# A change to a kernel

A Trainium2 kernel in raw Bass. Each change is traced through the code before it is run; then its result is given, and at the end why.

## The inputs

From the reference program:

~~~python
kernel_name = 'mk_conv_seq_d2_conv_nhwc192_r4_908793'
~~~

The reference program's inputs, by name, type and shape:

~~~text
x: float32 [32, 56, 56, 48]
L0_conv_W1: float32 [16, 48]
L0_conv_b1: float32 [16]
L0_conv_W2: float32 [16, 16]
L0_conv_b2: float32 [16]
L0_conv_mask_token: float32 [8, 16]
L0_conv_Wh: float32 [2304, 16]
L0_conv_bh: float32 [2304]
L0_conv_Wd: float32 [16, 48]
L0_conv_bd: float32 [16]
L0_conv_Wu: float32 [48, 16]
L0_conv_bu: float32 [48]
L1_conv_ln1_g: float32 [48]
L1_conv_ln1_b: float32 [48]
L1_conv_w_qkv: float32 [48, 144]
L1_conv_b_qkv: float32 [144]
L1_conv_bias_table: float32 [169, 6]
L1_conv_w_proj: float32 [48, 48]
L1_conv_b_proj: float32 [48]
L1_conv_ln2_g: float32 [48]
L1_conv_ln2_b: float32 [48]
L1_conv_w_ffn1: float32 [3, 3, 48, 192]
L1_conv_bn1_scale: float32 [192]
L1_conv_bn1_shift: float32 [192]
L1_conv_w_ffn2: float32 [1, 1, 192, 48]
L1_conv_bn2_scale: float32 [48]
L1_conv_bn2_shift: float32 [48]
~~~

## The kernel

This version passes the check below. Parts that the changes do not touch are left out, as marked.

~~~python
from contextlib import ExitStack
import numpy as np
# ... lines 3 to 8 stand in the diff
B, H, W, C = 32, 56, 56, 48
D, M = 16, 8
WS, SHIFT, HEADS = 7, 3, 6
HD = C // HEADS
HID = 4 * C
N = WS * WS
NWC = W // WS
HW = H * W
SCALE = 0.17677669529663687
EPS = 1e-3
TAPS = 9
GI = 128 // D
PAIRS = GI // 2
GROUPS = B // GI
P1 = 2 * C
R1 = 8
T1 = R1 * W
C1 = H // R1
STORES = 3
BO = 64
PP = BO + C
T2 = WS * W
RC = H // WS
CHUNKS = RC * B // 2
OP = BO + C + HEADS
HN = HEADS * N
DUOS = NWC // 2
YW = W + 2
TY = WS * YW
XP = W + SHIFT
class Pack:
    def __init__(self, shapes):
        self.place, self.width = {}, 0
        for name, (rows, cols) in shapes.items():
            self.place[name] = (rows, self.width, cols)
            self.width += cols
    def at(self, tile, name):
        rows, start, cols = self.place[name]
        return tile[0:rows, start:start + cols]
    def filled(self, arrays):
        out = np.zeros((128, self.width), np.float32)
        for name, (rows, start, cols) in self.place.items():
            out[0:rows, start:start + cols] = arrays[name].reshape(rows, cols)
        return out
PACK1 = Pack({
    "w1": (P1, PAIRS * 128), "wd": (P1, PAIRS * 128), "w2": (128, 128), "mt": (128, GI * M),
    "wh": (128, 2 * TAPS * D), "bh": (D, TAPS * D), "wu": (128, PAIRS * P1),
    "b1": (128, 1), "b2": (128, 1), "bd": (128, 1), "bu": (P1, 1),
    "same_image": (GI * M, 128), "same_k": (128, 128), "image": (128, GI), "ci": (128, 2 * D),
    "spread_ci": (D, 128),
})
PACK2 = Pack({
    "wq": (PP, PP), "wk": (PP, PP), "wv": (PP, 2 * C), "wvd": (PP, PP), "wp": (PP, PP),
    "g1": (PP, 1), "be1": (PP, 1), "bq": (PP, 1), "bk": (PP, 1), "bv": (PP, 1), "bp": (PP, 1),
    "g2": (PP, 1), "be2": (PP, 1), "rel": (2 * N, HN), "masked": (2 * N, 4 * N),
    "center": (PP, PP), "mean": (PP, PP), "head": (PP, HEADS), "eps": (PP, 1),
    "couple": (2 * N, 2), "vones": (2 * N, HEADS // 2 * HEADS), "den": (OP, PP),
# ... lines 66 to 72 stand in the diff
    ctx = ExitStack()
    with ctx:
        def sb(name, shape):
            return ctx.enter_context(nc.sbuf_tensor(name, shape, F32))
        def sem(name):
            return ctx.enter_context(nc.semaphore(name))
        cw = sb("cw1", [128, PACK1.width])
        xt = [sb(f"xt{k}", [P1, PAIRS, HW]) for k in range(2)]
        hidden = sb("hidden", [128, 2, T1])
        feat = sb("feat", [128, HW])
        mask = sb("mask", [GI * M, HW])
        down = sb("down", [128, H + 2, W + 2])
        conv = sb("conv", [128, 2, T1])
        cwt = sb("cwt", [128, TAPS, GI, D])
        prod = sb("prod", [128, T1])
        part = sb("part", [128, C1])
        mwf = sb("mwf", [128, 1])
        mdiag = sb("mdiag", [128, GI])
        mrep = sb("mrep", [128, 2, GI, D])
        lmax = sb("lmax", [GI * M, 1])
        nmax = sb("nmax", [GI * M, 1])
        lsum = sb("lsum", [GI * M, 1])
        rsum = sb("rsum", [GI * M, 1])
        msel = sb("msel", [GI * M, 128])
        ps = [ctx.enter_context(nc.psum_tensor(f"pa{i}", [128, 512], F32)) for i in range(8)]
        weights_in = sem("l0_weights_in")
        x_in = [sem(f"l0_x_in{k}") for k in range(2)]
        x_out = [sem(f"l0_x_out{k}") for k in range(2)]
        pad_zero = sem("l0_pad_zero")
        w1_done, wd_done, w2_done, mt_done = sem("w1_done"), sem("wd_done"), sem("w2_done"), sem("mt_done")
        relu_done, down_done, feat_done, logit_done = sem("relu_done"), sem("down_done"), sem("feat_done"), sem("logit_done")
        lmax_done, nmax_done, exp_done, rsum_done, msel_done = (
            sem("lmax_done"), sem("nmax_done"), sem("l0_exp_done"), sem("rsum_done"), sem("msel_done"))
        msum_done, part_done, mwf_done, mdiag_done = sem("msum_done"), sem("part_done"), sem("mwf_done"), sem("mdiag_done")
        rep_done, mrep_done, cw_done, cwt_done = sem("rep_done"), sem("mrep_done"), sem("cw_done"), sem("cwt_done")
        conv_done, gelu_done, up_done, x1_done = sem("conv_done"), sem("gelu_done"), sem("up_done"), sem("x1_done")
        def w(name):
            return PACK1.at(cw, name)
# ... lines 111 to 115 left out
        def cols(c):
            return slice(c * T1, (c + 1) * T1)
        block = ctx.enter_context(nc.Block())
        @block.sync
        def _(sp):
            sp.dma_start(cw[:, :], pack).then_inc(weights_in, 16)
            def load(k, g):
                for p in range(PAIRS):
                    sp.dma_start(xt[k][:, p, :], x[bass.ds((g * PAIRS + p) * P1, P1), :]).then_inc(x_in[k], 16)
            def store(k, g):
                whole = (RC - 1) * T2
                start, wrap = SHIFT * W, SHIFT * W
                for p in range(PAIRS):
                    pair = g * PAIRS + p
                    sp.dma_start(x1s[0:RC - 1, pair, :, :].rearrange("n c t -> c n t"),
                                 xt[k][:, p, start:start + whole].rearrange("c (n t) -> c n t", n=RC - 1)).then_inc(x_out[k], 16)
                    sp.dma_start(x1s[RC - 1, pair, :, 0:T2 - wrap], xt[k][:, p, start + whole:HW]).then_inc(x_out[k], 16)
                    sp.dma_start(x1s[RC - 1, pair, :, T2 - wrap:T2], xt[k][:, p, 0:wrap]).then_inc(x_out[k], 16)
            for k in range(2):
                load(k, k)
            for g in range(GROUPS):
                k = g % 2
                sp.wait_ge(x1_done, (g + 1) * C1 * PAIRS)
                store(k, g)
                if g + 2 < GROUPS:
                    sp.wait_ge(x_out[k], (g // 2 + 1) * PAIRS * STORES * 16)
                    load(k, g + 2)
            for k in range(2):
                sp.wait_ge(x_out[k], GROUPS // 2 * PAIRS * STORES * 16)
# ... lines 145 to 148 left out
        def _(pe):
            pe.wait_ge(weights_in, 16)
            with pe.Fori(0, GROUPS // 2) as gg:
                for k in range(2):
                    g = gg * 2 + k
                    pe.wait_ge(x_in[k], gg * (PAIRS * 16) + PAIRS * 16)
                    for c in range(C1 + 2):
                        if c < C1:
                            if c >= 2:
                                pe.wait_ge(relu_done, g * C1 + c - 1)
                            for p in range(PAIRS):
                                mm = pe.matmul(ps[c % 2][:, 0:T1], w1[:, p, :], xt[k][:, p, cols(c)],
# ... lines 161 to 166 left out
                            for p in range(PAIRS):
                                mm = pe.matmul(ps[2 + c % 2][:, 0:T1], wd[:, p, :], xt[k][:, p, cols(c)],
                                               start=p == 0, stop=p == PAIRS - 1)
                            mm.then_inc(wd_done, 1)
                        if 1 <= c <= C1:
# ... lines 172 to 174 left out
                            pe.matmul(ps[4 + (c - 1) % 2][:, 0:T1], w("w2"), hidden[:, (c - 1) % 2, :],
                                      start=True, stop=True).then_inc(w2_done, 1)
                        if c >= 2:
# ... lines 178 to 180 left out
                            pe.matmul(ps[6 + c % 2][0:GI * M, 0:T1], w("mt"), feat[:, cols(c - 2)],
                                      start=True, stop=True).then_inc(mt_done, 1)
                    pe.wait_ge(msel_done, g + 1)
                    for c in range(C1):
                        if c >= 2:
                            pe.wait_ge(part_done, g * C1 + c - 1)
                        pe.matmul(ps[6 + c % 2][:, 0:T1], msel[:, :], mask[:, cols(c)],
# ... lines 188 to 196 left out
                    for c in range(C1 + 1):
                        if c < C1:
                            if c >= 2:
                                pe.wait_ge(gelu_done, g * C1 + c - 1)
                            for t in range(TAPS):
                                mm = pe.matmul(ps[c % 2][:, 0:T1], cwt[:, t, :, :].rearrange("q i c -> q (i c)"),
                                               down[:, c * R1 + t // 3:c * R1 + t // 3 + R1, t % 3:t % 3 + W],
                                               start=t == 0, stop=t == TAPS - 1)
                            mm.then_inc(conv_done, 1)
                        if c >= 1:
                            pe.wait_ge(gelu_done, g * C1 + c)
                            for p in range(PAIRS):
                                if c >= 2:
                                    pe.wait_ge(x1_done, (g * C1 + c - 2) * PAIRS + p + 1)
                                pe.matmul(ps[2 + p][0:P1, 0:T1], wu[:, p, :], conv[:, (c - 1) % 2, :],
                                          start=True, stop=True).then_inc(up_done, 1)
        @block.scalar
        def _(act):
            act.wait_ge(weights_in, 16)
            act.wait_ge(pad_zero, 1)
            with act.Fori(0, GROUPS // 2) as gg:
                for k in range(2):
                    g = gg * 2 + k
                    for c in range(C1):
# ... lines 221 to 223 left out
                        act.activation(hidden[:, c % 2, :], ps[c % 2][:, 0:T1], ACT.Relu,
                                       bias=w("b1")).then_inc(relu_done, 1)
                        act.wait_ge(wd_done, g * C1 + c + 1)
                        act.activation(down[:, 1 + c * R1:1 + (c + 1) * R1, 1:1 + W],
                                       ps[2 + c % 2][:, 0:T1].rearrange("q (r n) -> q r n", r=R1),
# ... lines 229 to 232 left out
                    for c in range(C1):
# ... lines 234 to 236 left out
                        act.activation(conv[:, c % 2, :], ps[c % 2][:, 0:T1],
                                       ACT.Gelu_apprx_sigmoid).then_inc(gelu_done, 1)
        @block.vector
        def _(dve):
            dve.wait_ge(weights_in, 16)
            with dve.Fori(0, GROUPS // 2) as gg:
                for k in range(2):
                    g = gg * 2 + k
                    for c in range(C1 + 1):
                        if c < C1:
                            dve.wait_ge(w2_done, g * C1 + c + 1)
                            dve.tensor_scalar(feat[:, cols(c)], ps[4 + c % 2][:, 0:T1], w("b2"), None,
                                              op0=ALU.add).then_inc(feat_done, 1)
                        if c >= 1:
                            dve.wait_ge(mt_done, g * C1 + c)
                            dve.tensor_copy(mask[:, cols(c - 1)], ps[6 + (c - 1) % 2][0:GI * M, 0:T1]).then_inc(logit_done, 1)
# ... lines 253 to 255 left out
                    dve.tensor_scalar(nmax[:, :], lmax[:, :], -1.0, None, op0=ALU.mult).then_inc(nmax_done, 1)
# ... lines 257 to 259 left out
                    dve.tensor_scalar(msel[:, :], w("same_image"), rsum[:, 0:1], None, op0=ALU.mult).then_inc(msel_done, 1)
                    for c in range(C1):
                        dve.wait_ge(msum_done, g * C1 + c + 1)
                        dve.wait_ge(part_done, g * C1 + c)
                        dve.tensor_tensor_reduce(out=prod[:, :], in0=ps[6 + c % 2][:, 0:T1], in1=feat[:, cols(c)],
                                                 scale=1.0, scalar=0.0, op0=ALU.mult, op1=ALU.add,
# ... lines 266 to 269 left out
                    dve.tensor_scalar(mdiag[:, :], w("image"), mwf[:, 0:1], None, op0=ALU.mult).then_inc(mdiag_done, 1)
                    dve.wait_ge(rep_done, g + 1)
                    for s in range(2):
                        dve.tensor_tensor(mrep[:, s, :, :], ps[4][:, 0:GI].unsqueeze(2).to_broadcast([128, GI, D]),
                                          ci[:, s, :].unsqueeze(1).to_broadcast([128, GI, D]),
                                          ALU.mult).then_inc(mrep_done, 1)
                    dve.wait_ge(cw_done, g + 1)
                    image = w("image")
                    for i in range(GI):
                        ins = dve.tensor_scalar(cwt[:, :, i, :], ps[5][:, 0:TAPS * D].rearrange("q (t c) -> q t c", t=TAPS),
                                                image[:, i:i + 1], None, op0=ALU.mult)
                    ins.then_inc(cwt_done, 1)
                    for c in range(C1):
                        for p in range(PAIRS):
                            dve.wait_ge(up_done, (g * C1 + c) * PAIRS + p + 1)
                            dve.scalar_tensor_tensor(out=xt[k][:, p, cols(c)], in0=ps[2 + p][0:P1, 0:T1],
                                                     scalar=w("bu"), in1=xt[k][:, p, cols(c)],
                                                     op0=ALU.add, op1=ALU.add).then_inc(x1_done, 1)
def attention(nc, x1s, pack, x2s, ys):
    ctx = ExitStack()
    with ctx:
        def sb(name, shape):
            return ctx.enter_context(nc.sbuf_tensor(name, shape, F32))
        def sem(name):
            return ctx.enter_context(nc.semaphore(name))
# ... lines 295 to 299 left out
        xres = [sb(f"xres{a}", [PP, WS, W]) for a in range(2)]
# ... lines 301 to 308 left out
        vex = [sb(f"vex{a}", [2 * N, NWC, HEADS // 2, 2 * BO]) for a in range(2)]
# ... lines 310 to 312 left out
        osb = [sb(f"osb{a}", [OP, WS, W]) for a in range(2)]
        rden = sb("rden", [PP, T2])
        odiv = sb("odiv", [PP, T2])
        xo = [sb(f"xo{a}", [PP, WS, W]) for a in range(2)]
        xc2, sq2, lnv2, rstd2 = sb("xc2", [PP, T2]), sb("sq2", [PP, T2]), sb("lnv2", [PP, T2]), sb("rstd2", [PP, T2])
        y = [sb(f"y{a}", [PP, WS, YW]) for a in range(2)]
        ps_s = [ctx.enter_context(nc.psum_tensor(f"ps_s{i}", [128, 512], F32)) for i in range(3)]
        ps_t = ctx.enter_context(nc.psum_tensor("ps_t", [128, 2, 512], F32))
        ps_o = ctx.enter_context(nc.psum_tensor("ps_o", [128, 512], F32))
        ps_m = [ctx.enter_context(nc.psum_tensor(f"ps_m{i}", [128, 512], F32)) for i in range(2)]
        weights_in, zeroed, vones_set = sem("at_weights_in"), sem("at_zeroed"), sem("vones_set")
        folded, bias_mm, biases, bp_mm, tables, pad_set = (
            sem("folded"), sem("bias_mm"), sem("biases"), sem("bp_mm"), sem("tables"), sem("pad_set"))
        x_in = [sem(f"at_x_in{a}") for a in range(2)]
        x2_out = [sem(f"x2_out{a}") for a in range(2)]
        y_out = [sem(f"y_out{a}") for a in range(2)]
        wrapped, xres_set = sem("wrapped"), sem("xres_set")
        center_mm, xc_copied, squared, var_mm, ln_done, rstd_done, h_done, h_twice = (
            sem("center_mm"), sem("xc_copied"), sem("squared"), sem("var_mm"), sem("ln_done"), sem("rstd_done"), sem("h_done"),
            sem("h_twice"))
        q_mm, q_set, k_mm, k_set, v_mm, v_set, kex_set = (
            sem("q_mm"), sem("q_set"), sem("k_mm"), sem("k_set"), sem("v_mm"), sem("v_set"), sem("kex_set"))
        o_set, den_mm, rden_set, odiv_set, proj_mm, x2_set = (
            sem("o_set"), sem("den_mm"), sem("rden_set"), sem("odiv_set"), sem("proj_mm"), sem("x2_set"))
        center2_mm, xc2_copied, squared2, var2_mm, ln2_done, rstd2_done, ymul_done, y_set = (
            sem("center2_mm"), sem("xc2_copied"), sem("squared2"), sem("var2_mm"), sem("ln2_done"), sem("rstd2_done"),
            sem("ymul_done"), sem("y_set"))
        s_mm, s_biased, max_done, shifted, exp_done, t_mm, pt_set, pv_mm = (
            sem("s_mm"), sem("s_biased"), sem("max_done"), sem("shifted"), sem("exp_done"), sem("t_mm"), sem("pt_set"), sem("pv_mm"))
        def w(name):
            return PACK2.at(cw, name)
        pairs = B // 2
        def each_chunk(body):
            split = (RC - 1) * pairs // 2
# ... lines 347 to 349 left out
            for low, start, end in ((0, 1, split), (1, split, last)):
                with body.engine.Fori(start, end) as m:
                    body(m * 2, m, 0, low)
                    body(m * 2 + 1, m, 1, low)
# ... lines 354 to 361 left out
        block = ctx.enter_context(nc.Block())
        @block.sync
        def _(sp):
            sp.dma_start(cw[:, :], pack).then_inc(weights_in, 16)
            def load(n, a):
                for i in range(2):
                    sp.dma_start(xin[a][BO * i:BO * i + C, :, 0:W],
                                 x1s[n, C * i:C * i + C, :].rearrange("c (r n) -> c r n", r=WS)).then_inc(x_in[a], 16)
            def store(n, a):
                sp.wait_ge(x2_set, n + 1)
                sp.wait_ge(y_set, n + 1)
                for i in range(2):
                    sp.dma_start(x2s[n, C * i:C * i + C, :].rearrange("c (r n) -> c r n", r=WS),
                                 xo[a][BO * i:BO * i + C, :, :]).then_inc(x2_out[a], 16)
                    sp.dma_start(ys[n, C * i:C * i + C, :].rearrange("c (r n) -> c r n", r=WS),
                                 y[a][BO * i:BO * i + C, :, :]).then_inc(y_out[a], 16)
            def load_ahead(n, a):
                sp.wait_ge(xres_set, n + 1)
                sp.wait_ge(center_mm, n + 1)
                load(n + 2, a)
            sp.wait_ge(zeroed, 1)
            load(0, 0)
            load(1, 1)
            load_ahead(0, 0)
            load_ahead(1, 1)
            with sp.Fori(1, CHUNKS // 2 - 1) as m:
# ... lines 388 to 392 left out
            for a in range(2):
                sp.wait_ge(x2_out[a], CHUNKS // 2 * 32)
                sp.wait_ge(y_out[a], CHUNKS // 2 * 32)
        @block.gpsimd
        def _(pool):
            for a in range(2):
# ... lines 399 to 402 left out
                ins = pool.memset(xin[a][:, :, :], 0.0)
            ins.then_inc(zeroed, 1)
            pool.wait_ge(zeroed, 1)
            pool.wait_ge(weights_in, 16)
            ones = w("vones").rearrange("q (j h) -> q j h", j=HEADS // 2)
            for a in range(2):
                for win in range(NWC):
                    for o in (C, BO + C):
                        ins = pool.tensor_copy(vex[a][:, win, :, o:o + HEADS], ones)
            ins.then_inc(vones_set, 1)
            def twice(n):
# ... lines 414 to 416 left out
                pool.tensor_tensor(h[:, :, 1, :].rearrange("c w (r k) -> c w r k", r=WS), windows(xc[:, :]), windows(rstd[:, :]),
                                   ALU.mult).then_inc(h_twice, 1)
            def keys(n, half, a):
                pool.wait_ge(k_set, n + 1)
                if half == 0 and at_edges(n)[0]:
                    pool.wait_ge(s_mm, n * NWC - NWC)
                for win in range(half * 4, half * 4 + 4):
                    ins = pool.tensor_tensor(kex[a][:, win, :, :],
                                             ks[:, win, :].unsqueeze(1).to_broadcast([PP, HEADS, N]),
                                             w("head").unsqueeze(2).to_broadcast([PP, HEADS, N]), ALU.mult)
                ins.then_inc(kex_set, 1)
            def divide(n, a):
# ... lines 429 to 431 left out
                pool.tensor_tensor(odiv[:, :], osb[a][0:PP, :, :].rearrange("c r n -> c (r n)"), rden[:, :],
                                   ALU.mult).then_inc(odiv_set, 1)
            def normalize2(n, m, a):
# ... lines 435 to 437 left out
                pool.tensor_tensor(y[a][:, :, 1:1 + W], xc2[:, :].rearrange("c (r n) -> c r n", r=WS),
                                   rstd2[:, :].rearrange("c (r n) -> c r n", r=WS), ALU.mult).then_inc(ymul_done, 1)
            def body(n, m, a, low):
# ... lines 441 to 460 left out
        def _(pe):
            pe.wait_ge(weights_in, 16)
            for i, name in enumerate(("wq", "wk", "wvd")):
# ... lines 464 to 481 left out
            def transposes(n, d):
# ... lines 483 to 486 left out
                for i in range(2):
                    for j in range(HEADS // 2):
                        part = slice(j * 2 * N, (j + 1) * 2 * N)
# ... lines 490 to 505 left out
            def misc(bank, lhs, rhs, signal):
                pe.matmul(ps_m[bank][0:PP, 0:T2], lhs, rhs, start=True, stop=True).then_inc(signal, 1)
# ... lines 508 to 519 left out
            def value_rows(n, half):
                if half == 0:
                    pe.wait_ge(h_twice, n + 1)
                    pe.wait_ge(k_set, n + 1)
                for i in range(4):
                    win = 4 * half + i
                    mm = pe.matmul(ps_m[1 - half][0:2 * N, i * 2 * C:(i + 1) * 2 * C],
# ... lines 527 to 540 left out
            def body(n, m, a, low):
# ... lines 542 to 622 left out
        def _(act):
            act.preload_act_table_set("natural_log_exp_and_others")
            def wrap(n, m, a):
                act.wait_ge(x_in[a], m * 32 + 32)
                act.activation(xin[a][:, :, W:XP], xin[a][:, :, 0:SHIFT], ACT.Copy).then_inc(wrapped, 1)
# ... lines 628 to 639 left out
            def queries(n, a):
# ... lines 641 to 643 left out
                for i in range(2):
                    rows = slice(BO * i, BO * i + C)
                    act.activation(qbd[a][rows, :, i * N:(i + 1) * N], ps_m[0][rows, 0:T2].rearrange("c (w k) -> c w k", w=NWC),
                                   ACT.Identity, bias=bqs[rows, :]).then_inc(q_set, 1)
# ... lines 648 to 653 left out
            def outputs(n, half, a):
                act.wait_ge(pv_mm, n * DUOS + 2 * half + 2)
                for i, rows in enumerate((slice(0, BO), slice(BO, OP))):
                    ins = act.activation(
                        osb[a][rows, :, half * 4 * WS:(half + 1) * 4 * WS].rearrange("c r (w k) -> c w r k", w=4),
                        ps_o[rows, 0:4 * OP].rearrange("c (w n) -> c w n", w=4)[:, :, i * N:(i + 1) * N].rearrange(
                            "c w (r k) -> c w r k", r=WS), ACT.Copy)
                ins.then_inc(o_set, 1)
# ... lines 662 to 684 left out
            def body(n, m, a, low):
# ... lines 686 to 712 left out
            act.wait_ge(weights_in, 16)
            act.wait_ge(zeroed, 1)
# ... lines 715 to 732 left out
        def _(dve):
            dve.wait_ge(weights_in, 16)
            dve.tensor_scalar(wqs[:, :], w("wq"), w("g1"), SCALE, op0=ALU.mult, op1=ALU.mult).then_inc(folded, 1)
            dve.tensor_scalar(wks[:, :], w("wk"), w("g1"), None, op0=ALU.mult).then_inc(folded, 1)
            dve.tensor_scalar(wvs[:, :], w("wv"), w("g1"), None, op0=ALU.mult).then_inc(folded, 1)
            masked = w("masked").rearrange("q (s k) -> q s k", s=4)
            for s in range(4):
                dve.tensor_tensor(bias[:, s // 2, s % 2, :].rearrange("q (h k) -> q h k", h=HEADS),
                                  w("rel").rearrange("q (h k) -> q h k", h=HEADS),
                                  masked[:, s, :].unsqueeze(1).to_broadcast([2 * N, HEADS, N]), ALU.add).then_inc(tables, 1)
            dve.wait_ge(bias_mm, 1)
            dve.tensor_scalar(bqs[:, :], ps_m[0][0:PP, 0:1], w("bq"), SCALE, op0=ALU.add, op1=ALU.mult).then_inc(biases, 1)
            dve.tensor_scalar(bks[:, :], ps_m[0][0:PP, 1:2], w("bk"), None, op0=ALU.add).then_inc(biases, 1)
            dve.tensor_scalar(bvs[:, :], ps_m[0][0:PP, 2:3], w("bv"), None, op0=ALU.add).then_inc(biases, 1)
            dve.wait_ge(bp_mm, 1)
            dve.tensor_scalar(bps[:, :], ps_m[0][0:PP, 3:4], w("bp"), None, op0=ALU.add).then_inc(biases, 1)
            dve.wait_ge(biases, 4)
            dve.wait_ge(tables, 4)
            dve.wait_ge(zeroed, 1)
            dve.engine_nop().then_inc(pad_set, 1)
            def softmax_shift(n, d, low):
# ... lines 754 to 756 left out
                for k in range(2):
# ... lines 758 to 761 left out
                    dve.tensor_tensor(s_sb[i][:, k, :], ps_s[win % 3][0:2 * N, 0:HN],
                                      bias[:, low, int(win == NWC - 1), :], ALU.add).then_inc(s_biased, 1)
# ... lines 764 to 767 left out
                dve.tensor_tensor(s4, s4, mxi.unsqueeze(2).to_broadcast([2 * N, 2 * HEADS, N]),
                                  ALU.subtract).then_inc(shifted, 1)
            def normalize(n):
# ... lines 771 to 773 left out
                dve.tensor_tensor(h[:, :, 0, :].rearrange("c w (r k) -> c w r k", r=WS), windows(xc[:, :]), windows(rstd[:, :]),
                                  ALU.mult).then_inc(h_done, 1)
# ... lines 776 to 780 left out
            def residual(n, m, a):
# ... lines 782 to 786 left out
                cut = W - SHIFT
                dve.tensor_tensor(xo[a][:, :, SHIFT:W], rolled[:, :, 0:cut], xres[a][:, :, 0:cut], ALU.add)
                dve.tensor_tensor(xo[a][:, :, 0:SHIFT], rolled[:, :, cut:W], xres[a][:, :, cut:W], ALU.add).then_inc(x2_set, 1)
            def residual_in(n, a):
# ... lines 791 to 793 left out
                dve.tensor_scalar(xres[a][:, :, :], xin[a][:, :, SHIFT:XP], bps[:, 0:1], None, op0=ALU.add).then_inc(xres_set, 1)
            def value_rows(n, half, a):
                dve.wait_ge(v_mm, n * 2 + half + 1)
                if half == 0 and at_edges(n)[0]:
                    dve.wait_ge(pv_mm, n * DUOS - DUOS)
                rows = ps_m[1 - half][0:2 * N, 0:4 * 2 * C].rearrange("q (w i c) -> q w i c", w=4, i=2)
                to = vex[a][:, half * 4:half * 4 + 4, :, :]
                for head in range(HEADS):
                    own = slice(head * HD, (head + 1) * HD)
                    ins = dve.tensor_scalar(
                        to[:, :, head // 2, 0:2 * BO].rearrange("q w (i c) -> q w i c", i=2)[:, :, :, own],
                        rows[:, :, :, own], w("couple")[:, head % 2:head % 2 + 1], None, op0=ALU.mult)
                ins.then_inc(v_set, 1)
            def y_affine(n, a):
                dve.wait_ge(ymul_done, n + 1)
                dve.tensor_scalar(y[a][:, :, 1:1 + W], y[a][:, :, 1:1 + W], w("g2"), w("be2"),
                                  op0=ALU.mult, op1=ALU.add).then_inc(y_set, 1)
            def body(n, m, a, low):
                before2, before, after, _ = at_edges(n)
                softmax_shift(n, 0, low)
                softmax_shift(n, 1, low)
                if after:
                    normalize(n + 1)
                if before2:
                    y_affine(n - 2, a)
                softmax_shift(n, 2, low)
                if before:
                    reciprocals(n - 1)
                softmax_shift(n, 3, low)
                if after:
                    value_rows(n + 1, 0, 1 - a)
                    value_rows(n + 1, 1, 1 - a)
                if before:
                    residual(n - 1, m - 1 + a, 1 - a)
                if after:
                    residual_in(n + 1, 1 - a)
            normalize(0)
            residual_in(0, 0)
            dve.wait_ge(vones_set, 1)
            value_rows(0, 0, 0)
            value_rows(0, 1, 0)
            body.engine = dve
            each_chunk(body)
            n = CHUNKS - 1
            y_affine(n - 1, 0)
            reciprocals(n)
            residual(n, CHUNKS // 2 - 1, 1)
            y_affine(n, 1)
# ... lines 842 to 911 stand in the diff
            for a in range(2):
# ... lines 913 to 953 stand in the diff
            with act.Fori(0, B // 2) as m:
                for a in range(2):
                    image = m * 2 + a
                    for u in range(2 * C1):
                        act.wait_ge(h_mm, image * (2 * C1) + u + 1)
                        if u >= slots:
                            act.wait_ge(f_mm, image * C1 + (u - slots) // 2 + 1)
                        act.activation(hid[:, u % slots, :], ps_h[u % slots][0:half, 0:T1], ACT.Gelu,
# ... lines 962 to 979 stand in the diff
    x2s = nc.dram_tensor("x2_chunks", scratch, F32, kind="Internal").ap()
    ys = nc.dram_tensor("y_chunks", (RC, B // 2, 2 * C, TY), F32, kind="Internal").ap()
    def chunks(s):
        return s.rearrange("n p c t -> (n p) c t")
    layer0(nc, x, pack1, x1s)
    attention(nc, chunks(x1s), pack2, chunks(x2s), chunks(ys))
    feed_forward(nc, x2s, ys, pack3, out)
def packed_layer0(W1, b1, W2, b2, mask_token, Wh, bh, Wd, bd, Wu, bu):
    w1 = np.zeros((2, C, PAIRS, GI, D), np.float32)
    wd = np.zeros((2, C, PAIRS, GI, D), np.float32)
    wu = np.zeros((GI, D, PAIRS, 2, C), np.float32)
    w2 = np.zeros((GI, D, GI, D), np.float32)
    mt = np.zeros((GI, D, GI, M), np.float32)
    for i in range(GI):
        p, a = divmod(i, 2)
        w1[a, :, p, i, :] = W1.T
        wd[a, :, p, i, :] = Wd.T
        wu[i, :, p, a, :] = Wu.T
        w2[i, :, i, :] = W2.T
        mt[i, :, i, :] = mask_token.T
    wh = Wh.reshape(D, D, TAPS, D).transpose(1, 3, 2, 0).reshape(2, 128, TAPS * D).transpose(1, 0, 2)
    bht = bh.reshape(D, D, TAPS).transpose(1, 2, 0)
    ci = np.zeros((D // 2, D, 2, D), np.float32)
    for c in range(D):
        ci[c % (D // 2), :, c // (D // 2), c] = 1
    spread = np.tile(np.eye(D, dtype=np.float32), (1, GI))
    return PACK1.filled({
        "w1": w1, "wd": wd, "w2": w2, "mt": mt, "wh": wh, "bh": bht, "wu": wu,
        "b1": np.tile(b1, GI), "b2": np.tile(b2, GI), "bd": np.tile(bd, GI), "bu": np.tile(bu, 2),
        "same_image": np.kron(np.eye(GI), np.ones((M, D))), "same_k": np.kron(np.ones((GI, D // 2)), np.eye(D)),
        "image": np.kron(np.eye(GI), np.ones((D, 1))), "ci": ci, "spread_ci": spread,
    })
def both(v):
    out = np.zeros((PP,) + v.shape[1:], np.float32)
    out[0:C] = v
    out[BO:PP] = v
    return out
def diagonal(v):
    out = np.zeros((PP, PP), np.float32)
    out[0:C, 0:C] = v
    out[BO:PP, BO:PP] = v
    return out
def packed_attention(ln1_g, ln1_b, w_qkv, b_qkv, bias_table, w_proj, b_proj, ln2_g, ln2_b):
    r, c = (v.reshape(-1) for v in np.meshgrid(np.arange(WS), np.arange(WS), indexing="ij"))
    place = (r[:, None] - r[None, :] + WS - 1) * (2 * WS - 1) + (c[:, None] - c[None, :] + WS - 1)
    rel = bias_table[place].transpose(0, 2, 1)
    cut = WS - SHIFT
    row_cut = (r[:, None] < cut) != (r[None, :] < cut)
    col_cut = (c[:, None] < cut) != (c[None, :] < cut)
    none = np.zeros((N, N), bool)
    masked = np.stack([none, col_cut, row_cut, row_cut | col_cut], 1) * np.float32(-100.0)
    wv = np.zeros((PP, 2 * C), np.float32)
    wv[0:C, 0:C] = w_qkv[:, 2 * C:]
    wv[BO:PP, C:] = w_qkv[:, 2 * C:]
    head = np.kron(np.eye(HEADS), np.ones((HD, 1)))
    vones = np.zeros((2, N, HEADS // 2, HEADS), np.float32)
    for j in range(HEADS // 2):
        for i in range(2):
            vones[i, :, j, 2 * j + i] = 1
    den = np.zeros((OP, PP), np.float32)
    for o in (0, BO):
        den[o + C:o + C + HEADS, o:o + C] = head.T
    den[C, C:BO] = 1
    third = [slice(i * C, (i + 1) * C) for i in range(3)]
    return PACK2.filled({
        "wq": diagonal(w_qkv[:, third[0]]), "wk": diagonal(w_qkv[:, third[1]]), "wv": wv,
        "wvd": diagonal(w_qkv[:, third[2]]), "wp": diagonal(w_proj),
        "g1": both(ln1_g), "be1": both(ln1_b), "bq": both(b_qkv[third[0]]), "bk": both(b_qkv[third[1]]),
        "bv": both(b_qkv[third[2]]), "bp": both(b_proj), "g2": both(ln2_g), "be2": both(ln2_b),
        "rel": np.concatenate([rel, rel]), "masked": np.concatenate([masked, masked]),
        "center": diagonal(np.eye(C) - 1 / C), "mean": diagonal(np.full((C, C), 1 / C)),
        "head": both(head), "eps": np.full(PP, EPS, np.float32), "couple": np.kron(np.eye(2), np.ones((N, 1))), "vones": vones, "den": den,
        "ident": np.eye(2 * N),
    })
def packed_feed_forward(w_ffn1, bn1_scale, bn1_shift, w_ffn2, bn2_scale, bn2_shift):
    rest = 128 - 2 * C
# ... lines 1056 to 1062 stand in the diff
        "s2": bn2_scale, "t2": bn2_shift,
    })
def kernel(x, **weights):
    import concourse.bacc as bacc
    from concourse.bass_utils import run_bass_kernel_spmd
    a = {name: np.asarray(v) for name, v in weights.items()}
    def take(prefix, *names):
        return [a[prefix + name] for name in names]
    arrays = {
        "x": np.ascontiguousarray(np.asarray(x).reshape(B, HW, C).transpose(0, 2, 1)).reshape(B * C, HW),
        "pack1": packed_layer0(*take("L0_conv_", "W1", "b1", "W2", "b2", "mask_token", "Wh", "bh", "Wd", "bd", "Wu", "bu")),
        "pack2": packed_attention(*take("L1_conv_", "ln1_g", "ln1_b", "w_qkv", "b_qkv", "bias_table", "w_proj", "b_proj",
                                        "ln2_g", "ln2_b")),
        "pack3": packed_feed_forward(*take("L1_conv_", "w_ffn1", "bn1_scale", "bn1_shift", "w_ffn2", "bn2_scale",
                                           "bn2_shift")),
    }
    nc = bacc.Bacc("TRN2", target_bir_lowering=False, num_devices=1)
    aps = [nc.dram_tensor(name, v.shape, F32, kind="ExternalInput").ap() for name, v in arrays.items()]
    out = nc.dram_tensor("out", (B, C, HW), F32, kind="ExternalOutput").ap()
    program(nc, *aps, out)
    result = run_bass_kernel_spmd(nc, [arrays], core_ids=[0])
    return np.ascontiguousarray(result.results[0]["out"].transpose(0, 2, 1)).reshape(B, H, W, C)
~~~

## The check

Each version is built for the chip and then run in the instruction-level simulator with its race detector on. The run must end, and the outputs must be finite and agree with the reference within bounds. A version can fail by a data race, a semaphore race, a deadlock, NaN or inf, wrong values, a read of memory that it has not written, or a refusal by the build. The simulator fills memory that was never written with NaN and refuses most reads of bytes that still belong to an earlier tile.

## Change 1, to the kernel above

~~~diff
--- before.py
+++ after.py
@@ -3,6 +3,7 @@
 import concourse.bass as bass
 from concourse import mybir
 F32 = mybir.dt.float32
+F32R = mybir.dt.float32r
 ALU = mybir.AluOpType
 ACT = mybir.ActivationFunctionType
 AX = mybir.AxisListType
@@ -66,7 +67,7 @@
     "ident": (2 * N, 2 * N),
 })
 PACK3 = Pack({
-    "wa": (128, 3 * HID), "wb": (C, HID), "wf2": (HID // 2, 2 * C),
+    "wa": (128, 3 * HID), "wb": (PP, HID), "wf2": (HID // 2, 2 * C),
     "s1": (HID // 2, 2), "t1": (HID // 2, 2), "s2": (C, 1), "t2": (C, 1),
 })
 def layer0(nc, x, pack, x1s):
@@ -842,70 +843,85 @@
 def feed_forward(nc, x2s, ys, pack, out):
     ctx = ExitStack()
     with ctx:
-        def sb(name, shape):
-            return ctx.enter_context(nc.sbuf_tensor(name, shape, F32))
+        def sb(name, shape, dtype=F32):
+            return ctx.enter_context(nc.sbuf_tensor(name, shape, dtype))
         def sem(name):
             return ctx.enter_context(nc.semaphore(name))
         half = HID // 2
         rest = 128 - 2 * C
         slots = 4
         cw = sb("cw3", [128, PACK3.width])
-        ya = [sb(f"ya{a}", [128, H * YW]) for a in range(2)]
-        yb = [sb(f"yb{a}", [C, H * YW]) for a in range(2)]
+        wa_hi, wa_lo = sb("wa_hi", [128, 3 * HID], F32R), sb("wa_lo", [128, 3 * HID], F32R)
+        wb_hi, wb_lo = sb("wb_hi", [PP, HID], F32R), sb("wb_lo", [BO, HID], F32R)
+        ya = sb("ya", [128, H * YW])
+        yb = sb("yb", [PP, H * YW])
+        ya_hi = [sb(f"ya_hi{a}", [128, H * YW], F32R) for a in range(2)]
+        ya_lo = [sb(f"ya_lo{a}", [128, H * YW], F32R) for a in range(2)]
+        yb_sp = [sb(f"yb_sp{a}", [PP, H * YW], F32R) for a in range(2)]
         xr = [sb(f"xr{a}", [C, HW]) for a in range(2)]
         hid = sb("hid", [half, slots, T1])
         ps_h = [ctx.enter_context(nc.psum_tensor(f"ps_h{i}", [128, 512], F32)) for i in range(slots)]
         ps_f = [ctx.enter_context(nc.psum_tensor(f"ps_f{i}", [128, 512], F32)) for i in range(2)]
-        weights_in, zeroed = sem("ff_weights_in"), sem("ff_zeroed")
-        y_in = [sem(f"y_in{a}") for a in range(2)]
+        weights_in, zeroed, w_hi_set, w_lo_set = sem("ff_weights_in"), sem("ff_zeroed"), sem("w_hi_set"), sem("w_lo_set")
+        y_in = sem("y_in")
         x2_in = [sem(f"x2_in{a}") for a in range(2)]
         out_done = [sem(f"out_done{a}") for a in range(2)]
+        ya_hi_set, yb_hi_set, y_lo_set = sem("ya_hi_set"), sem("yb_hi_set"), sem("y_lo_set")
         h_mm, gelu_done, f_mm, shift_added, result = sem("h_mm"), sem("ff_gelu_done"), sem("f_mm"), sem("shift_added"), sem("result")
-        Y_DMAS, X_DMAS = 18, 3
+        Y_DMAS, X_DMAS = 27, 3
         def w(name):
             return PACK3.at(cw, name)
-        wa = w("wa").rearrange("q (k m) -> q k m", k=3)
+        def by_column(tile):
+            return tile[:, :].rearrange("q (k m) -> q k m", k=3)
         wf2 = w("wf2").rearrange("q (k m) -> q k m", k=2)
         block = ctx.enter_context(nc.Block())
         @block.sync
         def _(sp):
             sp.dma_start(cw[:, :], pack).then_inc(weights_in, 16)
-            sp.wait_ge(zeroed, 1)
-            def load_y(pair, a, tile, first, channels, shift, move):
+            sp.wait_ge(zeroed, 2)
+            def load_rows(pair, a, tile, first, channels, shift, move):
                 count = channels.stop - channels.start
                 src = ys[:, pair, a * C + channels.start:a * C + channels.stop, :]
                 mid = (RC - 1) * WS
                 to = (SHIFT + 1 - shift) * YW - move
                 sp.dma_start(tile[first:first + count, to:to + mid * YW].rearrange("c (n t) -> c n t", n=RC - 1),
-                             src[0:RC - 1, :, :].rearrange("n c t -> c n t")).then_inc(y_in[a], 16)
+                             src[0:RC - 1, :, :].rearrange("n c t -> c n t")).then_inc(y_in, 16)
                 low = H - SHIFT - mid - (1 if shift == 0 else 0)
                 to += mid * YW
-                sp.dma_start(tile[first:first + count, to:to + low * YW], src[RC - 1, :, 0:low * YW]).then_inc(y_in[a], 16)
+                sp.dma_start(tile[first:first + count, to:to + low * YW], src[RC - 1, :, 0:low * YW]).then_inc(y_in, 16)
                 skip = 1 if shift == 2 else 0
                 start = (H - SHIFT - mid + skip) * YW + move
                 size = (SHIFT - skip) * YW - move
                 to = (skip + 1 - shift) * YW
-                sp.dma_start(tile[first:first + count, to:to + size], src[RC - 1, :, start:start + size]).then_inc(y_in[a], 16)
-            def load(pair, a):
-                load_y(pair, a, ya[a], 0, slice(0, C), 0, 0)
-                load_y(pair, a, ya[a], C, slice(0, C), 1, 0)
-                load_y(pair, a, ya[a], 2 * C, slice(0, rest), 2, 0)
-                for kw in range(3):
-                    load_y(pair, a, yb[a], kw * (C - rest), slice(rest, C), 2, kw)
+                sp.dma_start(tile[first:first + count, to:to + size], src[RC - 1, :, start:start + size]).then_inc(y_in, 16)
+            def load_y(pair, a):
+                load_rows(pair, a, ya, 0, slice(0, C), 0, 0)
+                load_rows(pair, a, ya, C, slice(0, C), 1, 0)
+                load_rows(pair, a, ya, 2 * C, slice(0, rest), 2, 0)
+                for first in (0, BO):
+                    for kw in range(3):
+                        load_rows(pair, a, yb, first + kw * (C - rest), slice(rest, C), 2, kw)
+            def load_x(pair, a):
                 src = x2s[:, pair, a * C:(a + 1) * C, :]
                 mid, edge = (RC - 1) * T2, SHIFT * W
                 sp.dma_start(xr[a][:, edge:edge + mid].rearrange("c (n t) -> c n t", n=RC - 1),
                              src[0:RC - 1, :, :].rearrange("n c t -> c n t")).then_inc(x2_in[a], 16)
                 sp.dma_start(xr[a][:, edge + mid:HW], src[RC - 1, :, 0:T2 - edge]).then_inc(x2_in[a], 16)
                 sp.dma_start(xr[a][:, 0:edge], src[RC - 1, :, T2 - edge:T2]).then_inc(x2_in[a], 16)
-            load(0, 0)
-            load(0, 1)
+            load_y(0, 0)
+            load_x(0, 0)
+            load_x(0, 1)
+            sp.wait_ge(y_lo_set, 2)
+            load_y(0, 1)
             with sp.Fori(0, B // 2 - 1) as m:
                 for a in range(2):
-                    sp.wait_ge(result, (m * 2 + a) * C1 + C1)
-                    sp.dma_start(out[m * 2 + a, :, :], xr[a][:, :]).then_inc(out_done[a], 16)
+                    image = m * 2 + a
+                    sp.wait_ge(y_lo_set, image * 2 + 4)
+                    load_y(m + 1, a)
+                    sp.wait_ge(result, image * C1 + C1)
+                    sp.dma_start(out[image, :, :], xr[a][:, :]).then_inc(out_done[a], 16)
                     sp.wait_ge(out_done[a], m * 16 + 16)
-                    load(m + 1, a)
+                    load_x(m + 1, a)
             for a in range(2):
                 sp.wait_ge(result, (B - 2 + a) * C1 + C1)
                 sp.dma_start(out[B - 2 + a, :, :], xr[a][:, :]).then_inc(out_done[a], 16)
@@ -913,41 +929,44 @@
                 sp.wait_ge(out_done[a], B // 2 * 16)
         @block.gpsimd
         def _(pool):
-            for a in range(2):
-                for row in (0, H - 1):
-                    pool.memset(ya[a][:, row * YW:(row + 1) * YW], 0.0)
-                    ins = pool.memset(yb[a][:, row * YW:(row + 1) * YW], 0.0)
+            for row in (0, H - 1):
+                ins = pool.memset(ya[:, row * YW:(row + 1) * YW], 0.0)
             ins.then_inc(zeroed, 1)
         @block.tensor
         def _(pe):
-            pe.wait_ge(weights_in, 16)
+            def convolve(bank, a, c, k):
+                rows = slice(c * R1, (c + 1) * R1)
+                hidden = slice(k * half, (k + 1) * half)
+                def pixels(tile, kw):
+                    return tile.rearrange("q (r n) -> q r n", r=H)[:, rows, kw:kw + W]
+                for kw in range(3):
+                    for i, (weights, image) in enumerate(((wa_hi, ya_hi), (wa_hi, ya_lo), (wa_lo, ya_hi))):
+                        pe.matmul(ps_h[bank][0:half, 0:T1], by_column(weights)[:, kw, hidden],
+                                  pixels(image[a][:, :], kw), start=kw == 0 and i == 0, stop=False)
+                pe.matmul(ps_h[bank][0:half, 0:T1], wb_hi[:, hidden], pixels(yb_sp[a][:, :], 0), start=False, stop=False)
+                pe.matmul(ps_h[bank][0:half, 0:T1], wb_lo[:, hidden], pixels(yb_sp[a][0:BO, :], 0),
+                          start=False, stop=True).then_inc(h_mm, 1)
+            pe.wait_ge(w_lo_set, 2)
             with pe.Fori(0, B // 2) as m:
                 for a in range(2):
                     image = m * 2 + a
-                    yav = ya[a][:, :].rearrange("q (r n) -> q r n", r=H)
-                    ybv = yb[a][:, :].rearrange("q (r n) -> q r n", r=H)
-                    pe.wait_ge(y_in[a], m * (Y_DMAS * 16) + Y_DMAS * 16)
+                    pe.wait_ge(y_lo_set, image * 2 + 2)
                     for c in range(C1 + 1):
                         if c < C1:
-                            rows = slice(c * R1, (c + 1) * R1)
                             for k in range(2):
                                 u = 2 * c + k
-                                bank = u % slots
                                 if u >= slots:
                                     pe.wait_ge(gelu_done, image * (2 * C1) + u - slots + 1)
-                                for kw in range(3):
-                                    pe.matmul(ps_h[bank][0:half, 0:T1], wa[:, kw, k * half:(k + 1) * half],
-                                              yav[:, rows, kw:kw + W], start=kw == 0, stop=False)
-                                pe.matmul(ps_h[bank][0:half, 0:T1], w("wb")[:, k * half:(k + 1) * half],
-                                          ybv[:, rows, 0:W], start=False, stop=True).then_inc(h_mm, 1)
+                                convolve(u % slots, a, c, k)
                         if c >= 1:
                             pe.wait_ge(gelu_done, image * (2 * C1) + 2 * c)
-                            if c != 2:
-                                pe.wait_ge(result, image * C1 + max(c - 2, 0))
+                            if c >= 3:
+                                pe.wait_ge(result, image * C1 + c - 2)
                             for k in range(2):
                                 mm = pe.matmul(ps_f[c % 2][0:C, 0:T1], wf2[:, k, :], hid[:, (2 * c - 2 + k) % slots, :],
                                                start=k == 0, stop=k == 1)
                             mm.then_inc(f_mm, 1)
+                    pe.wait_ge(result, image * C1 + C1)
         @block.scalar
         def _(act):
             act.wait_ge(weights_in, 16)
@@ -962,18 +981,48 @@
                                        bias=w("t1")[:, u % 2:u % 2 + 1], scale=w("s1")[:, u % 2:u % 2 + 1]).then_inc(gelu_done, 1)
         @block.vector
         def _(dve):
+            dve.memset(yb[:, (H - 1) * YW - 2:], 0.0)
+            dve.memset(yb[BO // 2:BO, 0:(H - 1) * YW - 2], 0.0).then_inc(zeroed, 1)
             dve.wait_ge(weights_in, 16)
-            with dve.Fori(0, B // 2) as m:
+            dve.tensor_copy(wa_hi[:, :], w("wa")).then_inc(w_hi_set, 1)
+            dve.tensor_copy(wb_hi[:, :], w("wb")).then_inc(w_hi_set, 1)
+            dve.wait_ge(w_hi_set, 2)
+            dve.tensor_tensor(wa_lo[:, :], w("wa"), wa_hi[:, :], ALU.subtract).then_inc(w_lo_set, 1)
+            dve.tensor_tensor(wb_lo[:, :], w("wb")[0:BO, :], wb_hi[0:BO, :], ALU.subtract).then_inc(w_lo_set, 1)
+            def split_hi_a(image, a):
+                dve.wait_ge(y_in, image * (Y_DMAS * 16) + Y_DMAS * 16)
+                dve.tensor_copy(ya_hi[a][:, :], ya[:, :]).then_inc(ya_hi_set, 1)
+            def split_hi_b(image, a):
+                dve.tensor_copy(yb_sp[a][:, :], yb[:, :]).then_inc(yb_hi_set, 1)
+            def split_lo_a(image, a):
+                dve.wait_ge(ya_hi_set, image + 1)
+                dve.tensor_tensor(ya_lo[a][:, :], ya[:, :], ya_hi[a][:, :], ALU.subtract).then_inc(y_lo_set, 1)
+            def split_lo_b(image, a):
+                dve.wait_ge(yb_hi_set, image + 1)
+                dve.tensor_tensor(yb_sp[a][BO:PP, :], yb[BO:PP, :], yb_sp[a][BO:PP, :], ALU.subtract).then_inc(y_lo_set, 1)
+            steps = (split_hi_a, split_hi_b, split_lo_a, split_lo_b)
+            def add_shift(m, a):
+                dve.wait_ge(x2_in[a], m * (X_DMAS * 16) + X_DMAS * 16)
+                dve.tensor_scalar(xr[a][:, :], xr[a][:, :], w("t2"), None, op0=ALU.add).then_inc(shift_added, 1)
+            def image_done(m, a, split_next):
+                image = m * 2 + a
+                dve.wait_ge(shift_added, image + 1)
+                for c in range(C1):
+                    dve.wait_ge(f_mm, image * C1 + c + 1)
+                    cols = slice(c * T1, (c + 1) * T1)
+                    dve.scalar_tensor_tensor(out=xr[a][:, cols], in0=ps_f[(c + 1) % 2][0:C, 0:T1], scalar=w("s2"),
+                                             in1=xr[a][:, cols], op0=ALU.mult, op1=ALU.add).then_inc(result, 1)
+                    if split_next and 2 <= c < 2 + len(steps):
+                        steps[c - 2](image + 1, 1 - a)
+            for step in steps:
+                step(0, 0)
+            with dve.Fori(0, B // 2 - 1) as m:
                 for a in range(2):
-                    image = m * 2 + a
-                    dve.wait_ge(x2_in[a], m * (X_DMAS * 16) + X_DMAS * 16)
-                    dve.tensor_scalar(xr[a][:, :], xr[a][:, :], w("t2"), None, op0=ALU.add).then_inc(shift_added, 1)
-                    dve.wait_ge(shift_added, image + 1)
-                    for c in range(C1):
-                        dve.wait_ge(f_mm, image * C1 + c + 1)
-                        cols = slice(c * T1, (c + 1) * T1)
-                        dve.scalar_tensor_tensor(out=xr[a][:, cols], in0=ps_f[(c + 1) % 2][0:C, 0:T1], scalar=w("s2"),
-                                                 in1=xr[a][:, cols], op0=ALU.mult, op1=ALU.add).then_inc(result, 1)
+                    add_shift(m, a)
+                    image_done(m, a, True)
+            for a in range(2):
+                add_shift(B // 2 - 1, a)
+                image_done(B // 2 - 1, a, a == 0)
 def program(nc, x, pack1, pack2, pack3, out):
     scratch = (RC, B // 2, 2 * C, T2)
     x1s = nc.dram_tensor("x1_chunks", scratch, F32, kind="Internal").ap()
@@ -1056,7 +1105,7 @@
     half = HID // 2
     taps = w_ffn1.transpose(1, 0, 2, 3)
     wa = taps.reshape(3, 3 * C, HID)[:, 0:128].transpose(1, 0, 2)
-    wb = taps[:, 2, rest:].reshape(C, HID)
+    wb = both(taps[:, 2, rest:].reshape(C, HID))
     wf2 = w_ffn2.reshape(2, half, C).transpose(1, 0, 2)
     return PACK3.filled({
         "wa": wa, "wb": wb, "wf2": wf2, "s1": bn1_scale.reshape(2, half).T, "t1": bn1_shift.reshape(2, half).T,
~~~

### Trace

1. The hunks in diff order:
   - `F32R` is added.
   - PACK3 `wb` grows to (PP=112, HID).
   - `feed_forward`: `ya`/`yb` become single F32 staging tiles. New F32R tiles are `wa_hi/lo`, `wb_hi/lo`, and double `ya_hi`, `ya_lo`, `yb_sp`. `y_in` becomes one semaphore and `Y_DMAS` is 27.
   - sync: `load` splits into `load_y`/`load_x`, with new waits on `zeroed` 2 and `y_lo_set`.
   - gpsimd: only `ya` rows 0 and 55 are zeroed.
   - tensor: `convolve` issues 11 matmuls per bank, the `result` waits change, and an end-of-image wait is added.
   - vector: memsets, weight splits, image splits between results, and the last pair peeled.
   - packing: `both(...)` for `wb`.

2. Space. In bytes per partition: cw3 is 870*4 = 3480, split weights are 4608 + 1536, eight image tiles of 12992 are 103936, `xr` is 25088, `hid` is 7168. The sum is 145816, far below roughly 208 KiB. PSUM stays at six banks.

3. Is every byte of `yb` written before `tensor_copy(yb_sp[a], yb)`? With shift 2, `mid`=49 and `move`=kw, the DMAs fill [116-kw, 2958-kw), [2958-kw, 3190-kw) and [0, 116-kw), so [0, 3190-kw). For kw=2 that ends at 3188, where `yb[:, (H - 1) * YW - 2:]` starts zeroing. Rows are 0..47 and 64..111 in blocks of 16. Rows 48..63 come from the memset of 32..63 over [0,3188) plus the tail memset. All 112 rows are covered. Rows 32..47 are zeroed and then loaded, ordered by `sp.wait_ge(zeroed, 2)`.

4. Does losing the old row-0 memset of `yb` matter? Shift 2 writes row 0 from DRAM. Row 55 starts at 3190 and stays zero. Row 54 is read over 3132..3187, inside the data for each kw. The padding survives later images because no load reaches it.

5. `ya`: shift 0 fills [58,3248), shift 1 fills [0,3248), shift 2 fills [0,3190). The Pool memsets of rows 0 and 55 give the rest. Pool and Vector each add 1 to `zeroed`, and 2 is the total, so one alone cannot satisfy the wait. Both of Vector's memsets precede its increment on a strict FIFO queue.

6. `y_in` count: `load_y` makes 3 + 6 = 9 `load_rows` calls of 3 DMAs, 27. Image i waits for 432(i+1), image 31 for 13824. Can two loads share the semaphore in flight, the hazard the Trainium skill's DMA page warns of? Image 1 is loaded after `y_lo_set` 2, which follows `y_in` 432. In the loop `load_y(m + 1, a)` for image i+2 follows `y_lo_set` 2i+4, the split of image i+1, which itself waited for the full count of image i+1. The loads never overlap, and their overwriting of staging follows all four reads: each lo step waits for its hi step.

7. Split buffers. During image i, results c=2..5 run the steps for image i+1 into buffer 1-a, last read by image i-1. `f_mm` i*7+3 has been reached by then. The Trainium skill's tensor page says matmuls complete in program order, so image i-1's convolutions are finished. For a=1, image+1 = 2m+2 goes to buffer 0. The peeled image 30 splits image 31 into buffer 1, and image 31 splits nothing. The tensor wait `image * 2 + 2` needs both lo steps of the current image, and these follow both hi steps.

8. Is there a cycle of waits? Vector in image 0 needs image 1's load, which needs only the prologue splits. Vector in image i needs `load_y` of i+1, issued in sync iteration i-1. That needs the splits of image i (done during i-1) and iteration i-2's store, which needs image i-2's results. `load_x` of image i comes in iteration i-2, needing the splits of i-1, done during i-2, and the results of i-2. For i=30 the trips are 28 and 29; trip 29 waits for `y_lo_set` 62, reached during image 29. No cycle forms.

9. Tensor waits. `ps_f[c%2]` for c=3 needs result c'=0, count image*7+1, which is `c - 2`. For c=7 it is image*7+5, result c'=4, the one reading the same bank. For c=1 and c=2 the new end wait `image * C1 + C1` covers the previous image. Vector reaches it at c=6 once `f_mm` 7 arrives, and its split at c=5 needs no tensor work beyond that. `ps_h[0..3]` at an image's start are covered by the c=7 wait on `gelu_done` 14(image+1)-14+14. `hid` reuse for u<4 follows `h_mm`, issued behind the prior `f_mm` matmuls.

10. The tensor queue loses `weights_in`, yet reads `wf2` from `cw`. `w_lo_set` 2 is incremented by Vector after its own `weights_in` wait, so the order is carried over. `wa_lo` and `wb_lo` wait for `w_hi_set` 2.

11. Values. `wb` rows 0..47 and 64..111 hold the same taps, in kw-major blocks of 16, matching `first + kw * 16`. `wb_hi` over 112 rows gives hi*hi + hi*lo; `wb_lo` over 64 rows with the hi rows gives lo*hi. The `wa` triple does the same. Only lo*lo is dropped. One `start` opens the bank and every later matmul accumulates over the same 96 x 448 area.

12. Legality. Matmul pairs are both F32R, written by Vector instructions as F32R; counts 448, 56 and 96 are even. The in-place subtract has all operands at partition 64, one quadrant. The pixel view at kw=1 starts at an odd element; the Trainium skill requires only element-size alignment and states no stricter float32r rule. Contractions of 128, 112 and 64 all start at row 0, so no two distinct row positions meet in a bank.

13. `add_shift` waits 48(m+1) on `x2_in[a]`, three DMAs, and `image_done` waits on `shift_added`. Stores follow `result`, and reloads follow `out_done`.

14. No fault stands. The riskiest new access is the mid-image overwrite of `ya_hi[1 - a]` and `yb_sp[1 - a]`, closed by `dve.wait_ge(f_mm, image * C1 + c + 1)`. The remaining doubt is an unstated float32r build rule or tolerance. The forecast is a pass.

Verdict before the run: it passes the check (chance of passing: 83 in 100).

### Result

The version passed the check.

## Why change 1 passed

A near version failed with a data race:

~~~text
RaceCondition: Single-core race (core 0)
WRITE(yb) without proper synchronization with prior op WRITE(yb) which is Pool instruction #1458, but this WRITE is only synchronized with Pool instructions through #1456.
Prior Instruction I-4576 :  PL Memset out=[dt.float32@yb_set:[[3248, 112], [1, 58]]] mode=Const constant=0 
Current Instruction I-5241 : DVE Memset out=[dt.float32@yb_set+103936:[[3248, 32], [1, 3248]]] mode=Const constant=0  update:S[ff_zeroed]++1
~~~

From that version to this one:

~~~diff
--- before.py
+++ after.py
@@ -931,6 +931,5 @@
         def _(pool):
             for row in (0, H - 1):
-                pool.memset(ya[:, row * YW:(row + 1) * YW], 0.0)
-                ins = pool.memset(yb[:, row * YW:(row + 1) * YW], 0.0)
+                ins = pool.memset(ya[:, row * YW:(row + 1) * YW], 0.0)
             ins.then_inc(zeroed, 1)
         @block.tensor
@@ -983,5 +982,6 @@
         @block.vector
         def _(dve):
-            dve.memset(yb[BO // 2:BO, :], 0.0).then_inc(zeroed, 1)
+            dve.memset(yb[:, (H - 1) * YW - 2:], 0.0)
+            dve.memset(yb[BO // 2:BO, 0:(H - 1) * YW - 2], 0.0).then_inc(zeroed, 1)
             dve.wait_ge(weights_in, 16)
             dve.tensor_copy(wa_hi[:, :], w("wa")).then_inc(w_hi_set, 1)
~~~

The version holds at the start of `feed_forward`, where Pool and Vector both clear staging memory with no wait between them. Pool now clears only `ya`, with `pool.memset(ya[:, row * YW:(row + 1) * YW], 0.0)`. Every memset of `yb` is on Vector: columns 3188 to 3247 on all 112 partitions, then columns 0 to 3187 on partitions 32 to 63. No byte is cleared by both engines, and `sp.wait_ge(zeroed, 2)` holds the loads for both increments.

The near version also had Pool clear rows 0 and 55 of `yb`. The message names Pool's memset of 112 partitions by 58 columns, which is row 0, and Vector's memset of 32 partitions by 3248 columns at offset 103936, which is 32 * 3248, so partition 32. They meet in columns 0 to 57 of partitions 32 to 63. The wait on `zeroed` stands on the sync queue and orders neither writer against the other.

The deciding rule comes from the message: overlapping writes by two engines need synchronization. The Trainium skill's architecture page likewise says that engines run in parallel and meet only through semaphores.

Dropping the Pool clear of row 0 leaves no hole. The loads fill [0, 3190-kw), the tail memset begins at 3188, and Vector covers partitions 48 to 63. Both memsets wrote zero; the near version on a chip is not run.

The trace in hindsight. The forecast was right. Steps 3 to 5 decided it: coverage of `yb` without Pool, its tail from 3188, and both increments of `zeroed`. They never asked whether Pool and Vector write the same bytes of `yb`, the near version's fault; step 14 put the main risk in the later buffer overwrite instead. The zero side columns of `ys`, which no step checks, rest on left-out lines. In step 5, the first Vector memset being complete at the increment rests on FIFO order alone; the skill's Vector page calls the drain between operations no data-visibility fence, so it adds no firmer ground, and the support is the race detector's pass. Step 12 left open a float32r build rule and step 14 the tolerance; the pass settles both for this check, and nothing about the chip.

To carry over. When buffer clearing is divided between two engines, intersect the partition and column ranges of their memsets as well as checking that their union with the loads covers every byte read; a later wait by the DMA queue on both does not order the two writers.
